# A change to a kernel

A Trainium2 kernel in raw Bass. Each change is traced through the code before it is run; then its result is given, and at the end why.

## The inputs

From the reference program:

~~~python
kernel_name = 'mk_vit_tower_d2_tok_img768_r4_74bfb1'
~~~

The reference program's inputs, by name, type and shape:

~~~text
x: float32 [64, 3, 224, 224]
L0_tok_W: float32 [192, 768]
L0_tok_b: float32 [192]
L0_tok_class_token: float32 [1, 192]
L0_tok_pos_embed: float32 [197, 192]
L0_attn_W: float32 [3, 192, 192]
L0_ffn_Wg: float32 [3, 192]
L0_ffn_W1: float32 [3, 192, 768]
L0_ffn_b1: float32 [3, 768]
L0_ffn_W2: float32 [3, 768, 192]
L0_ffn_b2: float32 [3, 192]
L1_attn_w_qkv: float32 [576, 192]
L1_attn_w_proj: float32 [192, 192]
L1_attn_b_proj: float32 [192]
L1_ffn_fc1_w: float32 [768, 192]
L1_ffn_fc1_b: float32 [768]
L1_ffn_fc2_w: float32 [192, 768]
L1_ffn_fc2_b: float32 [192]
L1_ffn_gate_pair: float32 [6, 2, 192]
L1_ffn_atom_in_w: float32 [5, 768, 192]
L1_ffn_atom_in_b: float32 [5, 768]
L1_ffn_atom_out_w: float32 [5, 192, 768]
L1_ffn_atom_out_b: float32 [5, 192]
L1_ffn_balance_bias: float32 [6, 2]
~~~

## The kernel

This version passes the check below. Parts that the changes do not touch are left out, as marked.

~~~python
from contextlib import ExitStack
import concourse.bass as bass
from concourse import mybir
F32 = mybir.dt.float32
F32R = mybir.dt.float32r
I32 = mybir.dt.int32
ALU = mybir.AluOpType
ACT = mybir.ActivationFunctionType
AX = mybir.AxisListType.X
IMAGES, CHANNELS, SIDE = 64, 3, 224
GRID = 14
PS = SIDE // GRID
D = 192
F = 768
SEQ = GRID * GRID + 1
R = 99
T = 2
SP_ = R * T
KC = 96
NK = D // KC
DD = 256
HC = F // 128
TOKK = CHANNELS * PS * PS // 128
HEADS, HD = 12, 16
HALF = HEADS // 2
SLOT = 4 * HD
GROUPS = HEADS // 4
EXPERTS = 3
NCLS, ATOMS = 6, 5
EPS = 1e-5
PAIRS = IMAGES // 2
XROWS = 2 * CHANNELS * GRID
PX = [(0, 5), (5, 10), (10, 14)]
RING = 6
STAGED = 3
REGROUPED = 2
REGROUPS = GRID // REGROUPED
def norm_stages(n):
    return [f"stat{n}", f"norm{n}", f"turn{n}"]
def ffn_stages(n):
    return [f"hid{n}_0", f"hid{n}_1", f"hid{n}_2", f"out{n}_0", f"out{n}_1"]
AHEAD = ["x", "tok0", "tok1"] + norm_stages(1)
STAGES = (["q0", "v0", "s0", "p0", "o0"] + norm_stages(2)
          + ["route", "x", "tok0", "tok1", "stat1", "split", "norm1", "hid0_0", "hid0_1", "turn1",
             "hid0_2", "out0_0", "out0_1"] + norm_stages(3) + ["qk1_0", "qk1_1", "qk1_2", "v1"]
          + [("max", j) for j in range(HEADS // 2)] + ["maxT"] + [("att", s) for s in range(HEADS + 2)]
          + ["proj"] + norm_stages(4) + ffn_stages(1))
B_FIRST = 38
MERGE = ("bbbbbabbabbbbabbababbbabaababbbababaaabbaaabababararbaabrbabbbaabrbbarabbrbaaaaa"
# ... lines 50 to 52 left out
    first, second, parts = 0, B_FIRST, 0
# ... lines 54 to 68 left out
ORDER = merged_order()
TURN_BANK = {1: 3, 2: 3, 3: 0, 4: 1}
HIDDEN_BANK = [[1, 2, 0], [0, 1, 2]]
def vit_kernel(nc, x, tok_w, tok_b, cls_tok, pos, attn_w, wg, w1, b1, w2, b2, w_qkv, w_proj, b_proj,
               fc1_w, fc1_b, fc2_w, fc2_b, gate_pair, atom_in_w, atom_in_b, atom_out_w, atom_out_b,
               balance, out, scratch):
    with ExitStack() as ctx:
        def sb(name, shape, dt=F32, stack=ctx):
            return stack.enter_context(nc.sbuf_tensor(name, shape, dt))
        def sem(name):
            return ctx.enter_context(nc.semaphore(name))
        def both(name):
            return [sem(f"{name}_{p}") for p in range(2)]
# ... lines 82 to 94 left out
        v_wT = sb("v_wT", [128, 2, 2, D], F32R)
        fc1_wT = sb("fc1_wT", [128, 2, 2, HC * 128], F32R)
        wgT = sb("wgT", [128, 2, EXPERTS])
        proj_wT = sb("proj_wT", [128, GROUPS, D])
        bias_pair = sb("bias_pair", [128, 2, D], F32R)
        b2_split = sb("b2_split", [2, EXPERTS, D], F32R)
        fc1_bc = sb("fc1_bc", [128, HC])
        fc2_wT = sb("fc2_wT", [128, HC, D])
        with ExitStack() as early:
            tok_n = sb("tok_n", [KC, NK, F], stack=early)
            attn_n = sb("attn_n", [KC, 2, NK, D], stack=early)
            attn_v = sb("attn_v", [128, 2, D], stack=early)
            qkT = sb("qkT", [KC, 2, NK, D], stack=early)
            qkv_n = sb("qkv_n", [KC, 6, D], stack=early)
            proj_n = sb("proj_n", [KC, NK, HEADS, 32], stack=early)
            fc1_n = sb("fc1_n", [128, HC, D], stack=early)
            fc2_n = sb("fc2_n", [KC, NK, F], stack=early)
            wg_n = sb("wg_n", [EXPERTS, D], stack=early)
            row_add = sb("row_add", [R, T, D], stack=early)
            bias_rows = sb("bias_rows", [2, 2 + EXPERTS, D], stack=early)
            bias_high = sb("bias_high", [2, 2 + EXPERTS, D], F32R, early)
        with ExitStack() as loop:
            def two(name, shape, dt=F32, stack=loop):
                return [sb(f"{name}{p}", shape, dt, stack) for p in range(2)]
            w1_sb, stack = [], []
            for p in range(2):
                with ExitStack() as weights:
                    w1_sb.append(sb(f"w1_sb{p}", [128, 2, 2, F], F32R, weights))
                stack.append(sb(f"stack{p}", [SLOT + 1, 2 * HEADS, SP_], F32R, loop))
            slots = [stack[p][:].bitcast(F32).rearrange("k (h e) s -> k h (e s)", e=4) for p in range(2)]
            w2_sb = two("w2_sb", [128, HC, D])
            xnT = two("xnT", [128, 2, 2, SP_], F32R)
            tokT = two("tokT", [128, 2, 2, SP_], F32R)
            xin = sb("xin", [XROWS, PS, SIDE], stack=loop)
            xg = sb("xg", [XROWS, GRID, PS * PS], stack=loop)
            xT = sb("xT", [128, 2 * XROWS * GRID + 4], stack=loop)
            hx = two("hx", [R, T * D + T * DD])
            h = [hx[p][:, 0:T * D] for p in range(2)]
# ... lines 133 to 154 left out
            b2_pair = two("b2_pair", [128, D], F32R)
            nmax1 = two("nmax1", [R, T, 128])
            probs_first = [sb(f"probs_first{p}", [R, 2, T, SP_], stack=loop) for p in range(2)]
            with ExitStack() as raw:
                w1_raw = [sb(f"w1_raw{e}", [128, 2, F], stack=raw) for e in range(EXPERTS)]
                w1_stage = [sb(f"w1_stage{u}", [128, 2, F], F32R, raw) for u in range(STAGED)]
            hidT, hi, remainder = [], [], []
            for p in range(2):
                with ExitStack() as hid:
                    hidT.append(sb(f"hidT{p}", [128, HC, SP_], stack=hid))
                hi.append(sb(f"hi{p}", [KC, 4, SP_], F32R, loop))
                remainder.append(sb(f"low{p}", [KC, 4, SP_], F32R, loop))
            nmaxT = two("nmaxT", [2 * HEADS, SP_], F32R)
            inv1, sums1 = two("inv1", [128, SP_]), two("sums1", [128, SP_])
            probs = [(probs_first[p], sb(f"probs_rest{p}", [R, RING - 2, T, SP_], stack=loop)) for p in range(2)]
            probs0 = [probs[p][0][:, 0, :, :] for p in range(2)]
            turned = [probs[p][0][:, 1, :, :] for p in range(2)]
            headT = two("headT", [128, GROUPS, SP_])
            y = two("y", [R, T, D])
        atom_in_n = [sb(f"atom_in_n{a}", [128, HC, D]) for a in range(ATOMS)]
        atom_out_n = [sb(f"atom_out_n{a}", [KC, NK, F]) for a in range(ATOMS)]
        def ring(p, s):
            first, others = probs[p]
            return first[:, s % RING, :, :] if s % RING < 2 else others[:, s % RING - 2, :, :]
        cls = sb("cls", [IMAGES, NCLS, 2, D])
        clsT = sb("clsT", [KC, NK, NCLS, IMAGES])
# ... lines 181 to 194 left out
        banks = [ctx.enter_context(nc.psum_tensor(f"banks{p}", [128, 4, 512], F32)) for p in range(2)]
# ... lines 196 to 199 left out
        consts, zeros = sem("consts"), sem("zeros")
# ... lines 201 to 217 left out
        w1_loaded = both("w1_loaded")
        lparts_ready, weight_ready = both("lparts_ready"), both("weight_ready")
        hid_done, hid_ready, y_done = both("hid_done"), both("hid_ready"), both("y_done")
        qk_done, hi_ready, low_ready = both("qk_done"), both("hi_ready"), both("low_ready")
        stacked, nmax_placed = both("stacked"), both("nmax_placed")
# ... lines 223 to 233 left out
        w1_split = nc.dram_tensor("w1_split", (EXPERTS, 128, 2, 2, F), F32, kind="Internal").ap()
        b2_parts = nc.dram_tensor("b2_parts", (2, EXPERTS, D), F32, kind="Internal").ap()
        x_rows = x.rearrange("b c (y i) w -> (b c y) i w", i=PS)
        tok_v = tok_w.rearrange("(k p) d -> p k d", k=NK)
        def folded(src, width):
            jobs = []
            for c in range(0, HC, 2):
                jobs.append([src[:, k, cc::width] if width > 1 else src[:, k, cc * 128:(cc + 1) * 128]
                             for cc in (c, c + 1) for k in range(NK)])
            return jobs
        def feature_blocks(ws):
            return [[w[:, 0:128] for w in ws], [[w[:, 128:D], w[:, 128:D]] for w in ws]]
# ... lines 246 to 251 left out
        ATTN_TURNS = len(turns)
# ... lines 253 to 258 left out
        for k, ins in enumerate(feature_blocks([qkv_n[:, e, :] for e in (4, 5)])):
            turns.append((ins, v_wT[:, 0, k, :], 1.0, v_wT[:, 1, k, :]))
        for g in range(GROUPS):
            turns.append(([proj_n[:, k, 4 * g:4 * g + 4, :].rearrange("p h d -> p (h d)") for k in range(NK)],
                          proj_wT[:, g, :], None, None))
        for c in range(0, HC, 3):
            for k, ins in enumerate(feature_blocks([fc1_n[:, c + j, :] for j in range(3)])):
                dst = [fc1_wT[:, part, k, c * 128:(c + 3) * 128] for part in range(2)]
                turns.append((ins, dst[0], 1.0, dst[1]))
        for c, ins in zip(range(0, HC, 2), folded(fc2_n, HC)):
            turns.append((ins, fc2_wT[:, c:c + 2, :].rearrange("p a d -> p (a d)"), None, None))
        def head(n):
            return (n % 2) * HALF + n // 2
        def block_of(n, key):
            return (n // 2) * 4 + 2 * key + n % 2
        def route(c, r):
            left, right = c // 2, 3 + c % 2
            return (left, c % 2, right) if r == 0 else (right, c // 2, left)
        def clsT_v(k, a):
            if a < 3:
                return clsT[:, k, 2 * a:2 * a + 2, :]
            return clsT[:, k, a - 3::2, :]
        cls_turns = [([cls[:, c, 1, k * KC:(k + 1) * KC] for c in range(NCLS)],
                      clsT[:, k, :, :].rearrange("p n b -> p (n b)")) for k in range(NK)]
# ... lines 283 to 292 left out
        SUMS_STEP, SHIFT_STEP = 4, 13
        def x_tile(u):
            hh, q = divmod(u, 3)
            lo, hi = PX[q]
            dst = xT[:, hh * XROWS * GRID:(hh + 1) * XROWS * GRID].rearrange("p (r x) -> p x r", x=GRID)
            return dst[:, lo:hi, :], bank[0][u % 3][:, 0:(hi - lo) * XROWS].rearrange("p (x r) -> p x r", r=XROWS)
        def rows_of(a):
            return sum(b.shape[1] for b in a) if isinstance(a, list) else a.shape[1]
        def width(aps):
            return sum((a[0] if isinstance(a, list) else a).shape[0] for a in aps)
        def placings(j):
            ins, dst, _, low = turns[j]
            src = all_banks[j % 8][0:rows_of(ins[0]), 0:width(ins)]
            if len(dst.shape) == 3:
                src = src.rearrange("p (h d) -> p h d", d=HD)
            return [(src, dst, low)]
        def norm_count(n, it):
            if n == 1:
                return 1 if isinstance(it, int) and it == 0 else 4 * it - 1
            last = isinstance(it, int) and it == PAIRS - 1
            return 4 * it + {2: 2, 3: 4 - last, 4: 5 - last}[n]
        def run_stages(eng, stages):
            for name in AHEAD:
                stages(name, 0, 0)
            for name in AHEAD[1:]:
                stages(name, 1, 0)
            for k in range(REGROUPS):
                stages(("regroup", k), 0, 1)
            for name, p, behind, shift in ORDER:
                if not behind:
                    stages(name, p, shift)
            with eng.Fori(1, PAIRS - 2) as i:
                for name, p, _, shift in ORDER:
                    stages(name, p, i + shift if shift else i)
            for it in (PAIRS - 2, PAIRS - 1):
                for name, p, _, shift in ORDER:
                    if it + shift < PAIRS:
                        stages(name, p, it + shift)
            for name, p, behind, shift in ORDER:
                if behind and PAIRS + shift < PAIRS:
                    stages(name, p, PAIRS + shift)
        block = ctx.enter_context(nc.Block())
        @block.sync
        def _(sp):
# ... lines 337 to 340 left out
            for r in (0, 64):
                sp.dma_start(attn_v[r:r + 64, 1, :], attn_w[2, 128:D]).then_inc(ld_attn, 16)
            sp.wait_ge(zeros, 1)
            sp.dma_start(pos_b[0:R - 1, 0, :], pos[1:R, :]).then_inc(ld_tok, 16)
            sp.dma_start(pos_b[0:R - 1, 1, :], pos[R:SEQ, :]).then_inc(ld_tok, 16)
# ... lines 346 to 351 left out
            for k in range(NK):
                for m in range(2):
                    sp.dma_start(proj_n[:, k, m::2, 0:HD], w_proj[k * KC:(k + 1) * KC, m * KC:(m + 1) * KC]
                                 .rearrange("p (h d) -> p h d", d=HD)).then_inc(ld_late, 16)
            sp.dma_start(bias_rows[:, 0, :], b_proj.unsqueeze(0).broadcast_to([2, D])).then_inc(ld_late, 16)
            sp.dma_start(fc1_n[:], fc1_w.rearrange("(p c) d -> p c d", c=HC)).then_inc(ld_late, 16)
# ... lines 358 to 365 left out
            for u in range(2 * EXPERTS):
                sp.wait_ge(w1_low, u + 1)
                sp.dma_start(w1_split[u // 2, :, :, u % 2, :], w1_stage[u % STAGED][:].bitcast(F32)
                             ).then_inc(w1_stored[u % STAGED], 16)
            sp.dma_start(b2_parts, b2_split[:].bitcast(F32)).then_inc(b2_stored, 16)
            def stages(name, p, it):
                if name == "x" and not (isinstance(it, int) and it == PAIRS - 1):
                    sp.wait_ge(x_regrouped, REGROUPS * (it + 1))
                    sp.dma_start(xin[:], x_rows[bass.ds((it + 1) * XROWS, XROWS)]).then_inc(x_loaded, 16)
                if name == "route":
                    sp.wait_ge(expert_ready[p], it + 1)
                    sp.nop(nofuse=True)
                    e = sp.value_load(expert[p][0:1, 0:1], min_val=0, max_val=EXPERTS - 1)
                    if isinstance(it, int) and it == 0:
                        sp.wait_ge(b2_stored, 16)
                        for u in range(STAGED):
                            sp.wait_ge(w1_stored[u], 16 * (2 * EXPERTS // STAGED))
                    sp.dma_start(w1_sb[p][:].bitcast(F32).rearrange("p a k f -> p (a k f)"),
                                 w1_split[bass.ds(e, 1)].rearrange("o p a k f -> (o p) (a k f)")).then_inc(w1_loaded[p], 16)
                    sp.dma_start(b1_sb[p][:], b1[bass.ds(e, 1)].rearrange("o (p c) -> (o p) c", c=HC)
                                 ).then_inc(w1_loaded[p], 16)
                    sp.dma_start(b2_pair[p][0:2, :].bitcast(F32), b2_parts[:, bass.ds(e, 1), :].rearrange("r o d -> r (o d)")
                                 ).then_inc(w1_loaded[p], 16)
                    sp.dma_start(w2_sb[p][:], w2[bass.ds(e, 1)].rearrange("o (p c) d -> (o p) c d", c=HC)
                                 ).then_inc(experts_loaded[p], 16)
                if name == "qk1_1":
                    sp.wait_ge(hi_ready[p], 2 * it + 2)
                    q, k = slice(0, 2 * SP_), slice(2 * SP_, 4 * SP_)
                    high = hi[p][:].bitcast(F32).rearrange("p e s -> p (e s)")
                    rest = remainder[p][:].bitcast(F32).rearrange("p e s -> p (e s)")
                    sp.dma_start(slots[p][0:HD], high).then_inc(stacked[p], 16)
                    sp.dma_start(slots[p][HD:2 * HD, :, k], high[:, k]).then_inc(stacked[p], 16)
                    sp.dma_start(slots[p][2 * HD:3 * HD, :, q], high[:, q]).then_inc(stacked[p], 16)
                    sp.wait_ge(low_ready[p], 2 * it + 2)
                    sp.dma_start(slots[p][HD:2 * HD, :, q], rest[:, q]).then_inc(stacked[p], 16)
                    sp.dma_start(slots[p][2 * HD:3 * HD, :, k], rest[:, k]).then_inc(stacked[p], 16)
                    sp.dma_start(slots[p][3 * HD:SLOT], rest).then_inc(stacked[p], 16)
                if name == "maxT":
                    sp.wait_ge(nmaxT_ready[p], it + 1)
                    sp.dma_start(stack[p][SLOT:SLOT + 1].bitcast(F32), nmaxT[p][:].bitcast(F32)).then_inc(nmax_placed[p], 16)
                if name == "norm4":
                    sp.wait_ge(xn_ready[p], norm_count(4, it))
                    img = 2 * it + p
                    first_tile = hx[p][:, 0:2 * T * D].rearrange("p (k c) -> p k c", k=2)[:, :, 0:D]
                    sp.dma_start(scratch[bass.ds(img, 1), 1:NCLS].rearrange("o n k d -> (o n) k d"),
                                 first_tile[0:NCLS - 1]).then_inc(cls_stored[p], 16)
                    sp.dma_start(scratch[bass.ds(img, 1), 0:1].rearrange("o n k d -> (o n) k d"),
                                 first_tile[R - 1:R]).then_inc(cls_stored[p], 16)
                if name == "out1_1":
                    sp.wait_ge(out_ready[p], it + 1)
                    img = 2 * it + p
                    sp.dma_start(out[bass.ds(img, 1), NCLS:R].rearrange("o s d -> (o s) d"),
                                 y[p][NCLS - 1:R - 1, 0, :]).then_inc(stored[p], 16)
                    sp.dma_start(out[bass.ds(img, 1), R:SEQ].rearrange("o s d -> (o s) d"),
# ... lines 420 to 439 left out
        def _(pool):
# ... lines 441 to 450 left out
            def regroup(it, k):
                if k == 0:
                    pool.wait_ge(x_loaded, 16 * it + 16)
                    if not isinstance(it, int) or it:
                        pool.wait_ge(x_turned, 6 * it)
                    pool.nop(nofuse=True)
                lo, hi = k * REGROUPED, (k + 1) * REGROUPED
                dst = xg[:, lo:hi, :].rearrange("p x (i j) -> p i x j", j=PS)
                src = xin[:, :, lo * PS:hi * PS].rearrange("p i (x j) -> p i x j", j=PS)
                g.tensor_copy(dst, src).then_inc(x_regrouped, 1)
            for k in range(REGROUPS):
                regroup(0, k)
            def stages(name, p, it):
                if name[0] == "regroup":
                    regroup(it, name[1])
                if name[:4] == "stat":
                    n = norm_count(int(name[4]), it)
                    pool.wait_ge(moments_ready[p], n)
                    g.tensor_tensor(var_eps[p][:], moments[p][:, :, 1], eps[0:R, 0:T], ALU.add).then_inc(eps_added[p], 1)
                    pool.wait_ge(eps_added[p], n)
                    g.tensor_tensor(rstd[p][:], var_eps[p][:], minus_half[0:R, 0:T], ALU.pow).then_inc(rstd_ready[p], 1)
# ... lines 472 to 475 left out
        def _(pe):
# ... lines 477 to 509 left out
            def patches(p, t):
                for k in range(TOKK):
                    c, hh = k // 2, k % 2
                    at = (hh * XROWS + (p * CHANNELS + c) * GRID) * GRID + t * (R - 1)
                    yield xT[:, at:at + R], tok_wT[:, k, :]
            def accumulate(dst, pairs):
                pairs = list(pairs)
                for j, (a, b) in enumerate(pairs):
                    last = t_.matmul(dst, a, b, start=(j == 0), stop=(j == len(pairs) - 1))
                return last
            def products(x, w):
                return [(x(0, 0), w(0, 0)), (x(0, 0), w(1, 0)), (x(1, 0), w(0, 0)), (x(1, 1), w(0, 1)),
                        (x(1, 1), w(1, 1))]
            def tokens(p, t=None, xT=xnT):
                lo, end = (0, SP_) if t is None else (t * R, (t + 1) * R)
                return lambda part, k: xT[p][:, part, k, lo:end]
            def columns(w, cols=slice(None)):
                return lambda part, k: w[:, part, k, cols]
            def swapped(pairs):
                return [(b, a) for a, b in pairs]
            def turn_tokens(p, it, n, b):
                pe.wait_ge(xn_ready[p], norm_count(n, it))
                for t in range(T):
                    for k in range(2):
                        last = t_.transpose(b[:, k * SP_ + t * R:k * SP_ + (t + 1) * R],
                                            xn[p][:, t, k * 128:(k + 1) * 128], ident[0:R, 0:R])
                last.then_inc(xn_turned[p], 1)
            def values(p, it, b, w, xT):
                for t in range(T):
                    last = accumulate(b[0:R, t * D:(t + 1) * D], products(tokens(p, t, xT), columns(w)))
                last.then_inc(v_done[p], 1)
            def hidden(p, n, j, w, cols):
                for c in (2 * j, 2 * j + 1):
                    last = accumulate(bank[p][HIDDEN_BANK[n][j]][:, (c % 2) * SP_:(c % 2 + 1) * SP_],
                                      swapped(products(tokens(p), columns(w, cols(c)))))
                last.then_inc(hid_done[p], 1)
            def hid_out(p, it, n, t, w, pair):
                b = bank[p][3]
                for c in range(HC):
                    if t == 0 and c % 2 == 0:
                        pe.wait_ge(hid_ready[p], 6 * it + 3 * n + c // 2 + 1)
                    t_.matmul(b[0:R, t * D:(t + 1) * D], hidT[p][:, c, t * R:(t + 1) * R], w[:, c, :],
                              start=(c == 0), stop=False)
                last = t_.matmul(b[0:R, t * D:(t + 1) * D], ones_pair[:], pair, start=False, stop=True)
                if t == T - 1:
                    last.then_inc(y_done[p], 1)
            def stages(name, p, it):
                b = bank[p]
                if name == "x":
                    if not isinstance(it, int) or it:
                        pe.wait_ge(logit_ready[0], it)
                    for u in range(6):
                        hh, q = divmod(u, 3)
                        if u >= 3:
                            pe.wait_ge(x_placed_v if u % 2 else x_placed_a, 3 * it + (u - 3) // 2 + 1)
                        if hh == 0:
                            pe.wait_ge(x_regrouped, REGROUPS * it + (PX[q][1] + REGROUPED - 1) // REGROUPED)
# ... lines 567 to 605 left out
                elif name == "o0":
                    pe.wait_ge(p0T_ready[p], it + 1)
                    pe.wait_ge(v_ready[p], 2 * it + 1)
                    for t in range(T):
                        last = accumulate(b[2][0:R, t * D:(t + 1) * D],
                                          [(turned[p][:, kt, t * R:(t + 1) * R], vals[p][:, kt, :, 0:HD])
                                           for kt in range(T)])
                    last.then_inc(o0_done[p], 1)
                elif name == "route":
                    pe.wait_ge(xsum_ready[p], it + 1)
                    accumulate(b[1][0:R, 0:EXPERTS],
                               [(xsum[p][0:n, k:k + 1].broadcast_to([n, R]), wgT[0:n, k, :])
                                for k, n in enumerate((128, D - 128))]
                               ).then_inc(logit_done[p], 1)
                elif name[:4] == "hid0":
                    if name == "hid0_0":
                        pe.wait_ge(w1_loaded[p], 48 * it + 48)
                    hidden(p, 0, int(name[5]), w1_sb[p], lambda c: slice(c * 128, (c + 1) * 128))
                elif name[:4] == "out0":
                    if name == "out0_0":
                        pe.wait_ge(experts_loaded[p], 16 * it + 16)
                        if not (isinstance(it, int) and it == PAIRS - 1):
                            pe.wait_ge(xnT_ready[p], norm_count(1, it + 1))
                    hid_out(p, it, 0, int(name[5]), w2_sb[p], b2_pair[p][:])
                elif name in ("qk1_0", "qk1_1"):
                    pe.wait_ge(xnT_ready[p], norm_count(3, it))
                    j = int(name[4])
                    for e in (2 * j, 2 * j + 1):
                        last = accumulate(b[1 + j][0:KC, (e % 2) * SP_:(e % 2 + 1) * SP_], swapped(products(
                            tokens(p), columns(qk_wT, slice(e * KC, (e + 1) * KC)))))
                    last.then_inc(qk_done[p], 1)
                elif name == "v1":
                    values(p, it, b[0], v_wT, xnT)
                elif name[0] == "max":
                    j = name[1]
                    if j == 0:
                        pe.wait_ge(low_ready[p], 2 * it + 2)
                        pe.wait_ge(stacked[p], 96 * it + 96)
                        pe.wait_ge(v_ready[p], 2 * it + 2)
                    if j >= 2:
                        pe.wait_ge(nmax1_ready[p], 6 * it + j - 1)
                    for n in (2 * j, 2 * j + 1):
                        for t in range(T):
                            last = t_.matmul(b[n % 4][0:R, t * SP_:(t + 1) * SP_],
                                             stack[p][0:SLOT, block_of(n, 0), t * R:(t + 1) * R],
                                             stack[p][0:SLOT, block_of(n, 1), :], start=True, stop=True)
                    last.then_inc(s1_done[p], 1)
                elif name == "maxT":
                    pe.wait_ge(nmax1_ready[p], 6 * it + 6)
                    for t in range(T):
                        last = t_.transpose(b[0][:, t * R:(t + 1) * R], nmax1[p][:, t, :],
                                            ident[0:R, 0:R])
                    last.then_inc(nmax_turned[p], 1)
                elif name[0] == "att":
                    s = name[1]
                    if s < HEADS:
                        if s == 0:
                            pe.wait_ge(nmaxT_ready[p], it + 1)
                            pe.wait_ge(nmax_placed[p], 16 * it + 16)
                        if s >= 2:
                            pe.wait_ge(p1_ready[p], HEADS * it + s - 1)
                        for kt in range(T):
                            last = t_.matmul(b[s % 2][0:R, kt * SP_:(kt + 1) * SP_],
                                             stack[p][:, block_of(s, 1), kt * R:(kt + 1) * R],
                                             stack[p][:, block_of(s, 0), :], start=True, stop=True)
                        last.then_inc(st_done[p], 1)
                    if s % 4 == 1 and s > 4:
                        gr = s // 4 - 1
                        pe.wait_ge(p1_ready[p], HEADS * it + 4 * gr + 4)
                        if gr:
                            pe.wait_ge(heads_ready[p], GROUPS * it + gr)
                        for kt in range(T):
                            rows = R if kt == 0 else R - 1
                            for h in range(4 * gr, 4 * gr + 4):
                                r = (h % 4) * 32
                                last = t_.matmul(b[2][r:r + 32, 0:SP_], vals[p][0:rows, kt, head(h), :], ring(p, h)[0:rows, kt, :],
                                                 start=(kt == 0), stop=(kt == T - 1))
                        last.then_inc(heads_done[p], 1)
                elif name == "proj":
                    pe.wait_ge(heads_ready[p], GROUPS * it + GROUPS)
                    for t in range(T):
                        last = accumulate(b[0][0:R, t * D:(t + 1) * D],
                                          [(headT[p][:, gr, t * R:(t + 1) * R], proj_wT[:, gr, :])
                                           for gr in range(GROUPS)] + [(ones_pair[:], bias_pair[:, 0, :])])
                    last.then_inc(proj_done[p], 1)
                elif name[:4] == "hid1":
                    pe.wait_ge(xnT_ready[p], norm_count(4, it))
                    hidden(p, 1, int(name[5]), fc1_wT, lambda c: slice(c * 128, (c + 1) * 128))
                elif name[:4] == "out1":
                    hid_out(p, it, 1, int(name[5]), fc2_wT, bias_pair[:, 1, :])
            run_stages(pe, stages)
            n = 0
            pe.wait_ge(ld_cls, 48)
            pe.wait_ge(ld_atoms, 16 * (2 + 2 * ATOMS))
# ... lines 700 to 730 left out
        def _(dve):
            v = nc.vector
            v.memset(pos_b[:], 0.0)
            v.memset(row_add[:], 0.0)
            v.memset(proj_n[:], 0.0).then_inc(zeros, 1)
            v.memset(xT[:, 2 * XROWS * GRID:], 0.0)
            v.memset(ones[:], 1.0)
            v.memset(bias_pair[:].bitcast(F32), 0.0)
            for p in range(2):
                v.memset(b2_pair[p][:].bitcast(F32), 0.0)
            for p in range(2):
                v.memset(probs0[p][:, :, SEQ:SP_], 0.0)
                last = v.memset(vals[p][:], 1.0)
            last.then_inc(zeros, 1)
            for p in range(2):
                dve.sem_inc(cls_stored[p], 32)
                dve.sem_inc(stored[p], 32)
            dve.wait_ge(zeros, 2)
            dve.wait_ge(ld_tok, 16 * 7)
            dve.wait_ge(consts, 4)
            for p in range(2):
                last = v.memset(nmax1[p][:], 0.0)
            last.then_inc(zeros, 1)
            dve.wait_ge(zeros, 3)
            for p in range(2):
                for t in range(T):
                    v.memset(nmax1[p][:, t, 0:2 * HEADS].rearrange("p (h e) -> p h e", e=4)[:, :, 2:4], 1.0)
            v.tensor_reduce(upper_factor[:], ident[:, 64:128], AX, ALU.add, negate=True)
            v.tensor_copy(ones_pair[:], ones[:, 0:R])
            v.tensor_scalar(pair_factor[:], ident[0:2, 1:2], -1.0, None, ALU.mult).then_inc(zeros, 1)
            highs = 0
            for j, (_, dst, f, low) in enumerate(turns):
                if low is None:
                    dve.wait_ge(w_turned, j + 1)
                    v.tensor_copy(dst, placings(j)[0][0]).then_inc(w_placed, 1)
                else:
                    highs += 1
                    dve.wait_ge(w_high, highs)
                    for src, high, lo in placings(j):
                        last = v.scalar_tensor_tensor(out=lo, in0=src, scalar=f, in1=high.bitcast(F32),
                                                      op0=ALU.mult, op1=ALU.subtract)
# ... lines 772 to 780 left out
            dve.wait_ge(w_high, highs + 4)
            dve.wait_ge(zeros, 4)
            v.scalar_tensor_tensor(out=b2_split[:], in0=bias_high[:, 2:, :].bitcast(F32), scalar=pair_factor[:, 0:1],
                                   in1=bias_rows[:, 2:, :], op0=ALU.mult, op1=ALU.add)
# ... lines 785 to 795 left out
            def token_moments(p, it, n):
                dve.wait_ge(h_ready[p], norm_count(n, it))
                for t in range(T):
                    last = v.bn_stats(stats[p][:, t, :], (h_tok[p] if n == 1 else h_tiles[p])[:, t, :])
                last.then_inc(stats_ready[p], 1)
                dve.wait_ge(stats_ready[p], norm_count(n, it))
                dve.nop(nofuse=True)
                for t in range(T):
                    last = v.bn_aggr(moments[p][:, t, :], stats[p][:, t, :])
                last.then_inc(moments_ready[p], 1)
            def apply_norm(p, it, n):
                dve.wait_ge(rstd_ready[p], norm_count(n, it))
                for t in range(T):
                    for at, lo in ((0, 0), (D, 128)):
                        last = v.tensor_scalar(xn[p][:, t, at:at + D - lo], (h_tok[p] if n == 1 else h_tiles[p])[:, t, lo:D],
                                               moments[p][:, t, 0:1], rstd[p][:, t:t + 1], ALU.subtract, ALU.mult)
                last.then_inc(xn_ready[p], 1)
            def stages(name, p, it):
                b = bank[p]
                if name == "x":
                    for u in range(0, 6, 2):
                        dve.wait_ge(x_turned, 6 * it + u + 1)
                        dst, src = x_tile(u)
                        v.tensor_copy(dst, src).then_inc(x_placed_v, 1)
                elif name == "tok1":
                    dve.wait_ge(tok_done[p], it + 1)
# ... lines 822 to 843 left out
                elif name == "s0":
                    dve.wait_ge(s0_done[p], it + 1)
                    v.tensor_reduce(nmax0[p][:], b[0][0:R, 0:T * SP_].rearrange("p (t s) -> p t s", s=SP_)[:, :, 0:SEQ],
                                    AX, ALU.max, negate=True).then_inc(nmax0_ready[p], 1)
                elif name == "p0":
                    dve.wait_ge(p0_turned[p], it + 1)
# ... lines 850 to 863 left out
                elif name == "route":
                    dve.wait_ge(xnT_ready[p], norm_count(2, it))
                    v.tensor_reduce(xsum[p][:], b[TURN_BANK[2]][:, 0:2 * SP_].rearrange("p (k s) -> p k s", k=2)
                                    [:, :, 0:SEQ], AX, ALU.add).then_inc(xsum_ready[p], 1)
                    dve.wait_ge(logit_done[p], it + 1)
                    v.tensor_scalar(logit[p][:], b[1][0:R, 0:EXPERTS], 1.0 / SEQ, None, ALU.mult).then_inc(logit_ready[p], 1)
                    dve.wait_ge(logit_ready[p], it + 1)
                    v.tensor_reduce(nlmax[p][:], logit[p][:], AX, ALU.max, negate=True).then_inc(nlmax_ready[p], 1)
                    dve.wait_ge(nlmax_ready[p], it + 1)
                    v.tensor_scalar(below[p][:], logit[p][:, 0:2], nlmax[p][:, 0:1], 0.0, ALU.add,
# ... lines 874 to 887 left out
                elif name in ("qk1_0", "qk1_1"):
                    j = int(name[4])
                    dve.wait_ge(hi_ready[p], 2 * it + j + 1)
                    v.scalar_tensor_tensor(out=remainder[p][:, 2 * j:2 * j + 2, :].rearrange("p e s -> p (e s)"),
                                           in0=hi[p][:, 2 * j:2 * j + 2, :].bitcast(F32).rearrange("p e s -> p (e s)"),
                                           scalar=-1.0, in1=b[1 + j][0:KC, 0:2 * SP_],
                                           op0=ALU.mult, op1=ALU.add).then_inc(low_ready[p], 1)
                elif name[0] == "max":
                    j = name[1]
                    dve.wait_ge(s1_done[p], 6 * it + j + 1)
                    k = 2 * (j % 2)
                    src = banks[p][0:R, k:k + 2, 0:T * SP_].rearrange("p h (t s) -> p h t s", s=SP_)[:, :, :, 0:SEQ]
                    v.tensor_reduce(nmax1[p][:, :, 4 * j:4 * j + 2].rearrange("p t h -> p h t"), src, AX, ALU.max,
                                    negate=True).then_inc(nmax1_ready[p], 1)
                elif name == "maxT":
                    dve.wait_ge(nmax_turned[p], it + 1)
                    v.tensor_copy(nmaxT[p][:], b[0][0:2 * HEADS, 0:SP_]).then_inc(nmaxT_ready[p], 1)
                elif name[0] == "att" and name[1] % 4 == 1 and name[1] > 4:
                    gr = name[1] // 4 - 1
                    dve.wait_ge(heads_done[p], GROUPS * it + gr + 1)
                    dve.nop(nofuse=True)
                    v.stream_shuffle(sums1[p][:], b[2][:, 0:SP_], [HD + i % HD for i in range(2 * HD)]).then_inc(sums1_ready[p], 1)
                    dve.wait_ge(sums1_ready[p], GROUPS * it + gr + 1)
                    v.reciprocal(inv1[p][:], sums1[p][:]).then_inc(inv1_ready[p], 1)
                    dve.wait_ge(inv1_ready[p], GROUPS * it + gr + 1)
                    v.tensor_tensor(headT[p][:, gr, :], b[2][:, 0:SP_], inv1[p][:], ALU.mult).then_inc(heads_ready[p], 1)
                elif name == "proj":
                    dve.wait_ge(proj_done[p], it + 1)
# ... lines 916 to 936 left out
            def link(ins):
                step[0] += 1
                ins.then_inc(cls_step, 1)
                dve.wait_ge(cls_step, step[0])
# ... lines 941 to 944 left out
            def over_routes(a):
                return a.unsqueeze(2).broadcast_to([IMAGES, NCLS, 2])
# ... lines 947 to 981 left out
        def _(act):
            s_ = nc.scalar
            def softmax_weights(dst, src, nmax, total):
                for t in range(T):
                    last = s_.activation(dst[:, t, 0:SEQ], src[0:R, t * SP_:t * SP_ + SEQ], ACT.Exp,
                                         bias=nmax[:, t:t + 1], scale=1.0, accum_out=total[:, t:t + 1])
                return last
# ... lines 989 to 1002 left out
            for u in range(2 * EXPERTS):
                if u >= STAGED:
                    act.wait_ge(w1_stored[u % STAGED], 16 * (u // STAGED))
                s_.activation(w1_stage[u % STAGED][:, 0, :].rearrange("p (c f) -> p f c", c=HC),
                              w1_raw[u // 2][:, u % 2, :].rearrange("p (f c) -> p f c", c=HC), ACT.Copy).then_inc(w1_high, 1)
            def stages(name, p, it):
                b = bank[p]
                if name == "x":
                    for u in range(1, 6, 2):
                        act.wait_ge(x_turned, 6 * it + u + 1)
                        dst, src = x_tile(u)
                        s_.activation(dst, src, ACT.Copy).then_inc(x_placed_a, 1)
                elif name == "q0":
                    act.wait_ge(g_done[p], it + 1)
# ... lines 1017 to 1043 left out
                elif name in ("qk1_0", "qk1_1"):
                    j = int(name[4])
                    act.wait_ge(qk_done[p], 2 * it + j + 1)
                    s_.activation(hi[p][:, 2 * j:2 * j + 2, :].rearrange("p e s -> p (e s)"),
                                  b[1 + j][0:KC, 0:2 * SP_], ACT.Copy).then_inc(hi_ready[p], 1)
                elif name == "v1":
                    act.wait_ge(v_done[p], 2 * it + 2)
                    s_.activation(vals[p][:, :, :, 0:HD], b[0][0:R, 0:T * D].rearrange("p (t h d) -> p t h d", t=T, d=HD),
                                  ACT.Copy).then_inc(v_ready[p], 1)
                elif name[0] == "att" and name[1] < HEADS:
                    s = name[1]
                    if s >= RING:
                        act.wait_ge(heads_done[p], GROUPS * it + (s - RING) // 4 + 1)
                    act.wait_ge(st_done[p], HEADS * it + s + 1)
                    s_.activation(ring(p, s).rearrange("p k s -> p (k s)"),
                                  b[s % 2][0:R, 0:T * SP_], ACT.Exp).then_inc(p1_ready[p], 1)
# ... lines 1060 to 1069 left out
_INS = ["x", "L0_tok_W", "L0_tok_b", "L0_tok_class_token", "L0_tok_pos_embed", "L0_attn_W", "L0_ffn_Wg",
# ... lines 1071 to 1074 left out
def kernel(**inputs):
# ... lines 1076 to 1081 left out
    for name in _INS:
        a = _np.ascontiguousarray(inputs[name])
        arrays[f"in_{name}_dram"] = a
        args.append(nc.dram_tensor(f"in_{name}_dram", a.shape, _mybir.dt.from_np(a.dtype), kind="ExternalInput").ap())
    out = nc.dram_tensor("out_0_dram", (IMAGES, SEQ, D), _mybir.dt.float32, kind="ExternalOutput").ap()
    scratch = nc.dram_tensor("cls_scratch", (IMAGES, NCLS, 2, D), _mybir.dt.float32, kind="Internal").ap()
# ... lines 1088 to 1091 left out
~~~

## The check

Each version is built for the chip and then run in the instruction-level simulator with its race detector on. The run must end, and the outputs must be finite and agree with the reference within bounds. A version can fail by a data race, a semaphore race, a deadlock, NaN or inf, wrong values, a read of memory that it has not written, or a refusal by the build. The simulator fills memory that was never written with NaN and refuses most reads of bytes that still belong to an earlier tile.

## Change 1, to the kernel above

~~~diff
--- before.py
+++ after.py
@@ -32,7 +32,7 @@
 XROWS = 2 * CHANNELS * GRID
 PX = [(0, 5), (5, 10), (10, 14)]
 RING = 6
-STAGED = 3
+STAGED = 2
 REGROUPED = 2
 REGROUPS = GRID // REGROUPED
 def norm_stages(n):
@@ -100,6 +100,8 @@
         b2_split = sb("b2_split", [2, EXPERTS, D], F32R)
         fc1_bc = sb("fc1_bc", [128, HC])
         fc2_wT = sb("fc2_wT", [128, HC, D])
+        q_stack = [sb(f"q_stack{p}", [128, HEADS, SP_], F32R) for p in range(2)]
+        zero_row = sb("zero_row", [HEADS, SP_])
         with ExitStack() as early:
             tok_n = sb("tok_n", [KC, NK, F], stack=early)
             attn_n = sb("attn_n", [KC, 2, NK, D], stack=early)
@@ -116,12 +118,15 @@
         with ExitStack() as loop:
             def two(name, shape, dt=F32, stack=loop):
                 return [sb(f"{name}{p}", shape, dt, stack) for p in range(2)]
-            w1_sb, stack = [], []
+            w1_sb, k_stack, headT, inv1 = [], [], [], []
             for p in range(2):
                 with ExitStack() as weights:
                     w1_sb.append(sb(f"w1_sb{p}", [128, 2, 2, F], F32R, weights))
-                stack.append(sb(f"stack{p}", [SLOT + 1, 2 * HEADS, SP_], F32R, loop))
-            slots = [stack[p][:].bitcast(F32).rearrange("k (h e) s -> k h (e s)", e=4) for p in range(2)]
+                k_stack.append(sb(f"k_stack{p}", [128, HEADS, SP_], F32R, loop))
+                headT.append(sb(f"headT{p}", [128, GROUPS, SP_], stack=loop))
+                inv1.append(sb(f"inv1{p}", [128, SP_], stack=loop))
+            k_slots, q_slots = [[s[p][:].bitcast(F32).rearrange("k (h e) s -> k h (e s)", e=2) for p in range(2)]
+                                for s in (k_stack, q_stack)]
             w2_sb = two("w2_sb", [128, HC, D])
             xnT = two("xnT", [128, 2, 2, SP_], F32R)
             tokT = two("tokT", [128, 2, 2, SP_], F32R)
@@ -165,11 +170,10 @@
                 hi.append(sb(f"hi{p}", [KC, 4, SP_], F32R, loop))
                 remainder.append(sb(f"low{p}", [KC, 4, SP_], F32R, loop))
             nmaxT = two("nmaxT", [2 * HEADS, SP_], F32R)
-            inv1, sums1 = two("inv1", [128, SP_]), two("sums1", [128, SP_])
+            sums1 = two("sums1", [128, SP_])
             probs = [(probs_first[p], sb(f"probs_rest{p}", [R, RING - 2, T, SP_], stack=loop)) for p in range(2)]
             probs0 = [probs[p][0][:, 0, :, :] for p in range(2)]
             turned = [probs[p][0][:, 1, :, :] for p in range(2)]
-            headT = two("headT", [128, GROUPS, SP_])
             y = two("y", [R, T, D])
         atom_in_n = [sb(f"atom_in_n{a}", [128, HC, D]) for a in range(ATOMS)]
         atom_out_n = [sb(f"atom_out_n{a}", [KC, NK, F]) for a in range(ATOMS)]
@@ -269,8 +273,6 @@
             turns.append((ins, fc2_wT[:, c:c + 2, :].rearrange("p a d -> p (a d)"), None, None))
         def head(n):
             return (n % 2) * HALF + n // 2
-        def block_of(n, key):
-            return (n // 2) * 4 + 2 * key + n % 2
         def route(c, r):
             left, right = c // 2, 3 + c % 2
             return (left, c % 2, right) if r == 0 else (right, c // 2, left)
@@ -388,21 +390,26 @@
                                  ).then_inc(w1_loaded[p], 16)
                     sp.dma_start(w2_sb[p][:], w2[bass.ds(e, 1)].rearrange("o (p c) d -> (o p) c d", c=HC)
                                  ).then_inc(experts_loaded[p], 16)
-                if name == "qk1_1":
-                    sp.wait_ge(hi_ready[p], 2 * it + 2)
-                    q, k = slice(0, 2 * SP_), slice(2 * SP_, 4 * SP_)
-                    high = hi[p][:].bitcast(F32).rearrange("p e s -> p (e s)")
-                    rest = remainder[p][:].bitcast(F32).rearrange("p e s -> p (e s)")
-                    sp.dma_start(slots[p][0:HD], high).then_inc(stacked[p], 16)
-                    sp.dma_start(slots[p][HD:2 * HD, :, k], high[:, k]).then_inc(stacked[p], 16)
-                    sp.dma_start(slots[p][2 * HD:3 * HD, :, q], high[:, q]).then_inc(stacked[p], 16)
-                    sp.wait_ge(low_ready[p], 2 * it + 2)
-                    sp.dma_start(slots[p][HD:2 * HD, :, q], rest[:, q]).then_inc(stacked[p], 16)
-                    sp.dma_start(slots[p][2 * HD:3 * HD, :, k], rest[:, k]).then_inc(stacked[p], 16)
-                    sp.dma_start(slots[p][3 * HD:SLOT], rest).then_inc(stacked[p], 16)
+                if name in ("qk1_0", "qk1_1"):
+                    j = int(name[4])
+                    part = slice(2 * SP_ * j, 2 * SP_ * (j + 1))
+                    high = hi[p][:].bitcast(F32).rearrange("p e s -> p (e s)")[:, part]
+                    rest = remainder[p][:].bitcast(F32).rearrange("p e s -> p (e s)")[:, part]
+                    dst = (q_slots, k_slots)[j][p]
+                    if j == 0 and isinstance(it, int) and it == 0:
+                        sp.wait_ge(zeros, 2)
+                    sp.wait_ge(hi_ready[p], 2 * it + 1 + j)
+                    sp.dma_start(dst[0:HD], high).then_inc(stacked[p], 16)
+                    sp.dma_start(dst[(2 - j) * HD:(3 - j) * HD], high).then_inc(stacked[p], 16)
+                    if j == 0:
+                        sp.dma_start(q_stack[p][SLOT:SLOT + 1].bitcast(F32), zero_row[:]).then_inc(stacked[p], 16)
+                    sp.wait_ge(low_ready[p], 2 * it + 1 + j)
+                    sp.dma_start(dst[(1 + j) * HD:(2 + j) * HD], rest).then_inc(stacked[p], 16)
+                    sp.dma_start(dst[3 * HD:SLOT], rest).then_inc(stacked[p], 16)
                 if name == "maxT":
                     sp.wait_ge(nmaxT_ready[p], it + 1)
-                    sp.dma_start(stack[p][SLOT:SLOT + 1].bitcast(F32), nmaxT[p][:].bitcast(F32)).then_inc(nmax_placed[p], 16)
+                    sp.dma_start(q_stack[p][SLOT:SLOT + 1].bitcast(F32), nmaxT[p][0:HEADS].bitcast(F32)).then_inc(nmax_placed[p], 16)
+                    sp.dma_start(k_stack[p][SLOT:SLOT + 1].bitcast(F32), nmaxT[p][HEADS:].bitcast(F32)).then_inc(nmax_placed[p], 16)
                 if name == "norm4":
                     sp.wait_ge(xn_ready[p], norm_count(4, it))
                     img = 2 * it + p
@@ -640,15 +647,14 @@
                     j = name[1]
                     if j == 0:
                         pe.wait_ge(low_ready[p], 2 * it + 2)
-                        pe.wait_ge(stacked[p], 96 * it + 96)
+                        pe.wait_ge(stacked[p], 144 * it + 144)
                         pe.wait_ge(v_ready[p], 2 * it + 2)
                     if j >= 2:
                         pe.wait_ge(nmax1_ready[p], 6 * it + j - 1)
                     for n in (2 * j, 2 * j + 1):
                         for t in range(T):
                             last = t_.matmul(b[n % 4][0:R, t * SP_:(t + 1) * SP_],
-                                             stack[p][0:SLOT, block_of(n, 0), t * R:(t + 1) * R],
-                                             stack[p][0:SLOT, block_of(n, 1), :], start=True, stop=True)
+                                             q_stack[p][:, n, t * R:(t + 1) * R], k_stack[p][:, n, :], start=True, stop=True)
                     last.then_inc(s1_done[p], 1)
                 elif name == "maxT":
                     pe.wait_ge(nmax1_ready[p], 6 * it + 6)
@@ -661,13 +667,12 @@
                     if s < HEADS:
                         if s == 0:
                             pe.wait_ge(nmaxT_ready[p], it + 1)
-                            pe.wait_ge(nmax_placed[p], 16 * it + 16)
+                            pe.wait_ge(nmax_placed[p], 32 * it + 32)
                         if s >= 2:
                             pe.wait_ge(p1_ready[p], HEADS * it + s - 1)
                         for kt in range(T):
                             last = t_.matmul(b[s % 2][0:R, kt * SP_:(kt + 1) * SP_],
-                                             stack[p][:, block_of(s, 1), kt * R:(kt + 1) * R],
-                                             stack[p][:, block_of(s, 0), :], start=True, stop=True)
+                                             k_stack[p][:, s, kt * R:(kt + 1) * R], q_stack[p][:, s, :], start=True, stop=True)
                         last.then_inc(st_done[p], 1)
                     if s % 4 == 1 and s > 4:
                         gr = s // 4 - 1
@@ -738,6 +743,9 @@
             v.memset(bias_pair[:].bitcast(F32), 0.0)
             for p in range(2):
                 v.memset(b2_pair[p][:].bitcast(F32), 0.0)
+            v.memset(zero_row[:], 0.0)
+            for p in range(2):
+                v.memset(q_stack[p][SLOT:].bitcast(F32), 0.0)
             for p in range(2):
                 v.memset(probs0[p][:, :, SEQ:SP_], 0.0)
                 last = v.memset(vals[p][:], 1.0)
@@ -754,7 +762,7 @@
             dve.wait_ge(zeros, 3)
             for p in range(2):
                 for t in range(T):
-                    v.memset(nmax1[p][:, t, 0:2 * HEADS].rearrange("p (h e) -> p h e", e=4)[:, :, 2:4], 1.0)
+                    v.memset(nmax1[p][:, t, HEADS:2 * HEADS], 1.0)
             v.tensor_reduce(upper_factor[:], ident[:, 64:128], AX, ALU.add, negate=True)
             v.tensor_copy(ones_pair[:], ones[:, 0:R])
             v.tensor_scalar(pair_factor[:], ident[0:2, 1:2], -1.0, None, ALU.mult).then_inc(zeros, 1)
@@ -897,7 +905,7 @@
                     dve.wait_ge(s1_done[p], 6 * it + j + 1)
                     k = 2 * (j % 2)
                     src = banks[p][0:R, k:k + 2, 0:T * SP_].rearrange("p h (t s) -> p h t s", s=SP_)[:, :, :, 0:SEQ]
-                    v.tensor_reduce(nmax1[p][:, :, 4 * j:4 * j + 2].rearrange("p t h -> p h t"), src, AX, ALU.max,
+                    v.tensor_reduce(nmax1[p][:, :, 2 * j:2 * j + 2].rearrange("p t h -> p h t"), src, AX, ALU.max,
                                     negate=True).then_inc(nmax1_ready[p], 1)
                 elif name == "maxT":
                     dve.wait_ge(nmax_turned[p], it + 1)
~~~

### Trace

**Step 1. The hunks.**
- `STAGED` 3 to 2: `w1_stage` and `w1_stored`.
- New persistent `q_stack` [128, 12, 198] twice, `zero_row` [12, 198].
- `stack` becomes `k_stack` [128, 12, 198]; `headT` and `inv1` move next to it, over the freed `w1_sb`.
- `inv1`, `headT` and `block_of` removed from their old places.
- SP: stacking DMAs in `qk1_0` and `qk1_1`; two DMAs in `maxT`.
- PE: `stacked` 144, `nmax_placed` 32, all 128 rows as operands.
- DVE: memsets of `zero_row` and `q_stack[p][SLOT:]`; `nmax1` columns regrouped.

**Step 2. Staging with two slots.** Does the ring still balance? SP, u = 0..5, increments `w1_stored[u % 2]`. ACT waits at u=2 and 3 for 16, at u=4 and 5 for 32, which is `16 * (u // STAGED)`. The first `route` waits 16*(6//2) = 48 on each slot, and each gets three stores. The creation of `w1_stored` and the low-half code are left out. The printed counts agree.

**Step 3. Is the split of q and k unchanged?** `dst` is [16, 6, 396], the source [96, 396]; both hold 38016 elements in the same order as before. For q (j=0) high goes to rows 0:16 and 32:48, low to 16:32 and 48:64. For k (j=1) high goes to 0:16 and 16:32, low to 32:48 and 48:64. Row products are hh, lh, hl, ll, the four terms of the old layout. The old block (n//2)*4 + 2*key + n%2 becomes (n//2)*2 + n%2 = n, so indexing by `n` and `s` is right.

**Step 4. Counts.** j=0 issues five DMAs (two high, zero row, two low), j=1 four: 9*16 = 144, against `144 * it + 144`. `maxT` issues two: 32. At it=31 the targets are 4608 and 1024. Only full totals of one trip are waited for. The next trip's DMAs need `hi_ready`, then `qk_done`, which PE gives only after `max` has passed its `stacked` wait, so increments of two trips cannot mix.

**Step 5. Does stopping SP in `qk1_0` close a cycle?** SP waits for `hi_ready` and `low_ready` at 2*it+1; ACT waits only for `qk_done`, DVE only for `hi_ready`, PE for `xnT_ready`. None of these needs a DMA that stands behind SP in the shared order. No cycle.

**Step 6. Rows 65 to 127 of `k_stack`.** Who writes them before `max` reads `k_stack[p][:, n, :]`? No instruction under that name does. `w1_sb` is 2*2*768*4 = 12288 bytes per partition and is freed before `k_stack` (9504), `headT` (2376) and `inv1` (792) are placed, together 12672. So `k_stack` lies wholly inside `w1_sb`, and the `route` DMA fills all 128 partitions of it each trip. PE waits `w1_loaded` at 48*it+48 in `hid0_0`, before `max`. The bytes are finite weights, not NaN.

Their partners in `q_stack` are zero through `v.memset(q_stack[p][SLOT:].bitcast(F32), 0.0)`, starting at partition 64. Finite times zero adds nothing. What remains is whether the check objects to the change of name; these are static raw allocations with no tile release at run time, so nothing printed makes such a read refused.

**Step 7. Row 64.** In `max` it must give zero: q row 64 is rewritten by the `zero_row` DMA each trip, k row 64 holds weights. In `att`, q row 64 is `nmaxT[0:12]` and k row 64 `nmaxT[12:24]`. `max` j writes columns 2j, 2j+1, so 0 to 11; the memset puts ones in 12 to 23. The score gains -max times 1. The `maxT` DMAs overwrite row 64 only after `nmaxT_ready`, which follows PE transposes issued after all `max` matmuls; the Trainium skill states that matmuls complete in program order. The zero DMA of the next trip follows `qk_done`, after the old `att` reads.

**Step 8. First use of `q_stack`.** Does the DVE memset race with the DMA or PE? The memsets precede the second `zeros` increment, and SP waits `zeros` at 2 at it=0. If p=1 reached `qk1_0` first with a register index, its own wait would be missing; but SP has already executed p=0's wait on the same sequencer. PE is ordered behind through `stacked`.

**Step 9. `headT` and `inv1` over `w1_sb`.** Can the next `route` load strike them? SP waits `expert_ready`; DVE gives that after `logit_done`, which PE issues after the earlier `proj`, the last reader of `headT`. `proj` waited for `heads_ready`, after DVE's last use of `inv1`. Conversely DVE writes them after `heads_done`, later than all `hid0` reads. Likewise the `k_stack` DMAs follow `qk_done`, issued after `hid0_2`. Both directions are closed.

**Step 10. Shifted addresses.** Early tensors span 42240 bytes. `w2_sb` now lies at 25408 to 34624, `xnT` at 34624 to 40960, `tokT0` from 40960, so `w2_sb` reaches 64 bytes into `bias_rows`, and the last two cover the rest of it and `bias_high`. Could a first `xnT` write come too soon? It needs the transpose after `xn_ready`, and DVE reaches `apply_norm` only after its setup, which includes the `b2_split` read. The `w2_sb` loads follow `expert_ready`, behind DVE setup and PE turns. `xin` starts at 47296, past the early area. The atom buffers cover 0 to 53760 of the loop area; their loads are left out, so their order is not decided here.

**Step 11. Space.** Persistent growth is 19008 + 792. The loop loses 38016 - 25344 = 12672 at the front and 6336 at the back, net +792. The tail is now 31584; the raw staging is 30720, and would be 36864 with three stages, so `STAGED = 2` keeps it beneath. The total cannot be formed.

**Step 12. Operands.** The reshaping DMA from [12, 198] into [1, 12, 198] carries equal element counts. Matmuls have 128 rows, 99 stationary columns and 198 moving columns, within one bank. F32 bitcasts are used for memset and DMA alike. No rule is broken.

**Step 13. Weighing.** No printed line shows a fault. The riskiest new access is PE's read of `k_stack` rows 65 to 127, closed by the `w1_sb` DMA with `w1_loaded` and by the zero memset of `q_stack[p][SLOT:]`. Residual risks are the cross-name read, the hidden atom loads and the unseen space total. The forecast is a pass.

Verdict before the run: it passes the check (chance of passing: 77 in 100).

### Result

The version read memory that it had not written, or went out of bounds.

~~~text
RuntimeError: Attempt to read data for sbuf tensor k_stack0 (id: 43) accessed memory that's potentially conflicting with
  - w1_sb0 (line 77, 
~~~

## Trying a fix

The message, cut after `line 77,`, refuses a read of `k_stack0` because bytes of it still belong to `w1_sb0`. The stacking DMAs write `k_stack[p]` only in rows 0 to 63, and `maxT` writes row 64 after the `max` matmuls. But `max` now reads `k_stack[p][:, n, :]`, all 128 rows, so rows 64 to 127 are still what the `route` DMA wrote as `w1_sb0`. Finite weights against zero rows of `q_stack` do not make them written; step 6 cleared this wrongly. The old operands stopped at `SLOT` or row 64. A repair must write rows 64 to 127 in every trip, after `hid0_2` and before `max`, for both p. A DVE memset ahead of `low_ready` does this, keeps the 128-row operands and needs no new count.

~~~diff
--- before.py
+++ after.py
@@ -897,4 +897,6 @@
                     j = int(name[4])
                     dve.wait_ge(hi_ready[p], 2 * it + j + 1)
+                    if j == 0:
+                        v.memset(k_stack[p][SLOT:].bitcast(F32), 0.0)
                     v.scalar_tensor_tensor(out=remainder[p][:, 2 * j:2 * j + 2, :].rearrange("p e s -> p (e s)"),
                                            in0=hi[p][:, 2 * j:2 * j + 2, :].bitcast(F32).rearrange("p e s -> p (e s)"),
~~~

The memset follows `hi_ready`, hence `qk_done`, hence PE's `hid0` reads of `w1_sb` and the previous trip's `att` reads. The next DVE instruction raises `low_ready`, for which `max` waits at 2*it+2; the later `maxT` DMA into row 64 and the next `route` load follow too. Rows 0 to 63 are disjoint from it. No count or space total changes. What remains is the left-out atom loads over shifted addresses, so a pass is likely. Chance of passing: 78 in 100.

The patched version passed the check.

The run confirms the cause: once rows 64 to 127 are written under `k_stack`, the refusal is gone. The patched version was not run on a chip. The memset meets the ownership rule; by the code the scores are what they were, since `q_stack` is zero in those rows, so it changes what the check sees and no result. Writing the rows is not the only repair, as "must" in the try has it: operands cut to `0:SLOT` in `max` and `0:SLOT + 1` in `att` would also read only rows written under `k_stack`, but would give up the 128-row operands. It gives up no part of the change and costs one DVE write per p and trip. Before `low_ready` in `qk1_1` it would serve as well. No other hunk was tested alone.

## Why change 1 failed

The deciding rule is the check's own text: most reads of bytes that still belong to an earlier tensor are refused, whatever values they hold, and `max`'s matmul read of `k_stack` is one of them. Before the change every row of both operands had been written under `stack`.

By the code, the unwritten rows were finite weights, ordered by `w1_loaded`, against zeros: only the checker objects. The failing version on a chip is not run.

The trace in hindsight. Step 6 found the exact place and closed it wrongly: "nothing printed makes such a read refused". It assumed that raw allocations carry no ownership because no tile is released at run time, although the printed check says that the simulator "refuses most reads of bytes that still belong to an earlier tile". Step 7 saw that in `max` "k row 64 holds weights" and did not put the same question to that row.

Step 13 repeated the error with "No printed line shows a fault" and by offering the `w1_sb` DMA as a line that closes the read; that DMA is the very write that gives the bytes to the other tensor. Finiteness and semaphore order answered the question of NaN and of a race, not the question of ownership.

The residual risks that step 13 named besides, the atom loads and the space total, did not show: the patched version passed with both unchanged.

To carry over. Where raw allocations overlap, check that each byte that a read covers was last written under the name that reads it, in every trip of the loop; zeros in the partner operand do not satisfy this checker.
